# A change to a kernel

A Trainium2 kernel in raw Bass. Each change is traced through the code before it is run; then its result is given, and at the end why.

## The inputs

From the reference program:

~~~python
kernel_name = 'mk_xattn_ffn_d1_seqx_r2_5da952'
~~~

The reference program's inputs, by name, type and shape:

~~~text
x: float32 [16, 512, 512]
ctx_2048: float32 [16, 512, 1024]
mask_BxS2_if0: int32 [16, 512]
L0_xattn_W_in: float32 [512, 512]
L0_xattn_b_in: float32 [512]
L0_xattn_g_res: float32 [512]
L0_xattn_g_init: float32 [1024]
L0_ffn_W_r: float32 [512, 512]
L0_ffn_W_k: float32 [512, 512]
L0_ffn_W_v: float32 [512, 512]
L0_ffn_mu_r: float32 [512]
L0_ffn_mu_k: float32 [512]
~~~

## The kernel

This version passes the check below. Parts that the changes do not touch are left out, as marked.

~~~python
import math
from contextlib import ExitStack
import numpy as np
import concourse.bass as bass
from concourse import mybir
F32 = mybir.dt.float32
F32R = mybir.dt.float32r
BF16 = mybir.dt.bfloat16
I32 = mybir.dt.int32
U32 = mybir.dt.uint32
U8 = mybir.dt.uint8
ALU = mybir.AluOpType
ACT = mybir.ActivationFunctionType
P = 128
# ... lines 15 to 17 left out
RING = 3
class Batch:
    def __init__(self, q, off):
        self.q, self.off = q + off // RING if isinstance(q, int) else q, off
        if isinstance(q, int):
            self.off = off % RING
        self.fixed = isinstance(q, int)
        self.slot = off % RING
    def number(self):
        return self.q * RING + self.off
    def plus(self, n):
        return Batch(self.q, self.off + n)
    def round(self):
        return self.q + self.off // RING
    def exists(self, count):
        return not self.fixed or 0 <= self.number() < count
def reached(eng, semaphore, batch, per_batch, done):
    value = batch.number() * per_batch + done
    if isinstance(value, int) and value <= 0:
        return
    eng.wait_ge(semaphore, value)
# ... lines 39 to 59 left out
def build(nc, x, x_turned, ctx, patch_lens, w_in, b_in, columns, g_init, w_r, w_k, w_v, out):
    B, S, D = x.shape
    DG = ctx.shape[2]
    C = D // P
    T = S // P
# ... lines 65 to 74 left out
    with ExitStack() as stack:
        def sb(name, shape, dt=F32):
            return stack.enter_context(nc.sbuf_tensor(name, shape, dt))
        def sem(name):
            return stack.enter_context(nc.semaphore(name))
        def sems(names):
            return [sem(name) for name in names.split()]
        bank = [stack.enter_context(nc.psum_tensor(f"bank{i}", [P, 512], F32)) for i in range(8)]
# ... lines 83 to 87 left out
        bn_c, mv_c, v_c, rs_c = (sb(f"{n}_c", [P, k]) for n, k in (("bn", 12), ("mv", 2), ("v", 2), ("rs", 1)))
        cols = sb("cols", [P, 5, C])
# ... lines 90 to 94 left out
        wt_hi = [sb(f"w{n}_hi", [P, C, D], F32R) for n in "irkv"]
        wt_lo = [sb(f"w{n}_lo", [P, C, D], F32R) for n in "irkv"]
        WIN, WR, WK, WV = range(4)
        ring = [sb(f"ring{i}", [P, T, D]) for i in range(RING)]
        xt = sb("xt", [P, C, S])
        xt_hi, xt_lo = sb("xt_hi", [P, C, S], F32R), sb("xt_lo", [P, C, S], F32R)
        normed = sb("normed", [P, T, D])
        xk_hi, xk_lo = sb("xk_hi", [P, C, S], F32R), sb("xk_lo", [P, C, S], F32R)
        xr_hi, xr_lo = sb("xr_hi", [P, C, S], F32R), sb("xr_lo", [P, C, S], F32R)
        gate = sb("gate", [P, T, D])
        scratch = sb("scratch", [P, 4, S])
        ctx_rows = sb("ctx_rows", [P, DG])
# ... lines 107 to 110 left out
        g_ctx = sb("g_ctx", [P, D])
# ... lines 112 to 114 left out
        ctx_squared = sb("ctx_squared", [P, DG], BF16)
# ... lines 116 to 126 left out
        counts = normed[:, 0:2, :].rearrange("p a b -> p (a b)").bitcast(BF16).rearrange("p (w n) -> p w n", n=N)
        low_hot = scratch[:, 0:2, :].rearrange("p a b -> p (a b)").bitcast(BF16).rearrange("p (w n) -> p w n", n=N)
        high_hot = scratch[:, 2, :].bitcast(BF16).rearrange("p (h n) -> p h n", n=N)
        limb_sums, shifted = (part(normed[:, 2, :], n, [P, 4, N], I32) for n in (0, 4 * N))
        averages = normed[:, 3, :].rearrange("p (c m) -> p c m", c=C)
        limbs, pairs = part(u, 0, [P, 4, N], BF16), part(u, 2 * N, [P, 2, N], I32)
        place, place_low, place_high = (part(u, n * N, [P, 1, N], I32)[:, 0, :] for n in (4, 5, 6))
        wrapped = u[:, 7 * N:8 * N]
        low_of, high_of = (part(far_scanned, n * N // 2, [P, 1, N], BF16)[:, 0, :] for n in (0, 1))
        marks, marks_so_far, not_first = (part(far_scanned, (n + 1) * B * H16 // 2 - N, [W32, B, H16], BF16) for n in range(3))
# ... lines 137 to 143 stand in the diff
        x_loaded = [sem(f"x_loaded{i}") for i in range(RING)]
        xt_half_loaded, xt_next_loaded, xt_loaded, ctx_loaded = sems("xt_half_loaded xt_next_loaded xt_loaded ctx_loaded")
        table_loaded = sem("table_loaded")
        half_ready, ident_ready, average_ready, counts_ready, decay_ready, decay_hi_ready, decay_lo_ready = sems(
            "half_ready ident_ready average_ready counts_ready decay_ready decay_hi_ready decay_lo_ready")
        zero_ready, ones_ready, upto_ready, minus_ready, shifts_ready, blocks_ready, far_ones_ready, g_ready, mus_ready = sems(
            "zero_ready ones_ready upto_ready minus_ready shifts_ready blocks_ready far_ones_ready g_ready mus_ready")
        s_filled, limbs_ready, limbs_summed, place_step, hots_ready, marks_counted, marks_ready = sems(
            "s_filled limbs_ready limbs_summed place_step hots_ready marks_counted marks_ready")
# ... lines 153 to 155 left out
        w_hi_ready, w_lo_ready = ([sem(f"w{n}_{part}_ready") for n in "irkv"] for part in ("hi", "lo"))
        bn_a_done, mv_a_done, v_a_done, rs_a_done, first_half_read = sems("bn_a_done mv_a_done v_a_done rs_a_done first_half_read")
        xt_hi_ready, xt_lo_ready, proj_done, x2_ready = sems("xt_hi_ready xt_lo_ready proj_done x2_ready")
        ms_c_done, v_c_done, rs_c_done = sems("ms_c_done v_c_done rs_c_done")
# ... lines 160 to 165 left out
        far_carried, far_s, far_copied, far_stored, far_over = sems("far_carried far_s far_copied far_stored far_over")
        bn_b_done, mv_b_done, v_b_done, rs_b_done, yn_ready, yn_turned, yt_ready = sems(
            "bn_b_done mv_b_done v_b_done rs_b_done yn_ready yn_turned yt_ready")
        early_v, early_rs = sems("early_v early_rs")
        carried, mixed, mix_hi_ready, mix_lo_ready = sems("carried mixed mix_hi_ready mix_lo_ready")
        r_done, gate_ready, k_done, relu_ready, square_ready, ka_hi_ready, ka_lo_ready = sems(
            "r_done gate_ready k_done relu_ready square_ready ka_hi_ready ka_lo_ready")
# ... lines 173 to 177 left out
        def tile(t):
            return slice(t * P, (t + 1) * P)
        def is_first(b, n=0):
# ... lines 181 to 186 stand in the diff
            return (xt_hi, xt_lo) if is_last(b) else (xr_hi, xr_lo)
        def scan_bank(b):
            return bank[7 if is_first(b, 1) else SCAN]
        def first_bank(b, t):
            return bank[4 + t if is_first(b) else t]
        def half_tile(h):
            return slice(h * D // 2, (h + 1) * D // 2)
        def half_bank(h, t):
            return bank[(1 - h) * 4 + t]
# ... lines 196 to 206 left out
        def far_earlier(eng, b):
            return 0 if is_first(b) else eng.value_load(far_table[0:1, bass.ds(b.number() + B, 1)], min_val=0, max_val=B - 1)
        block = stack.enter_context(nc.Block())
        @block.sync
        def _(sp):
            def load_w(w, rows):
                sp.dma_start(staged[w][:, :, :], rows.rearrange("(c p) d -> p c d", p=P)).then_inc(w_loaded[w], 16)
            def load_x(b):
                sp.dma_start(ring[b.slot][:, :, :], x_rows[b.number()]).then_inc(x_loaded[b.slot], 16)
# ... lines 216 to 222 stand in the diff
            for c in range(C):
                load_part(staged[WIN], w_in, c, 1, win_loaded[c])
            load_part(xt, x_turned[0], 0, C // 2, xt_half_loaded)
            load_ctx(Batch(0, 0))
            load_part(xt, x_turned[0], C // 2, C // 2, xt_loaded)
            sp.dma_start(g_ctx[:, :], g_init[0:D].partition_broadcast(P)).then_inc(g_ctx_loaded, 16)
            load_x(Batch(0, 0))
# ... lines 230 to 245 stand in the diff
                for n, (k, _) in enumerate(steps_of_scan):
                    if n == 0:
                        reached(sp, u_ready, b, 1, 1)
                    else:
                        reached(sp, earlier_added, since, STEPS, n)
                    of = scanned if n else u
                    sp.dma_start(above[k:k + MOST, :], of[0:MOST, :]).then_inc(earlier_loaded, 16)
                    sp.dma_start(above[k + MOST:P, :], of[MOST:P - k, :]).then_inc(rest_loaded, 16)
            def store_scan(b):
                reached(sp, s_copied, b, 1, 1)
                rows_added(sp, b.plus(-1))
                sp.dma_start(s_rows[0:P, :], scanned[:, :]).then_inc(s_stored, 16)
            def iteration(b):
                new = b.plus(2)
                if new.exists(B) and not is_first(new, 1):
# ... lines 261 to 265 left out
                    if is_first(new, 2):
                        sp.wait_ge(w_lo_ready[WK], C)
                        sp.wait_ge(w_lo_ready[WR], C)
# ... lines 269 to 273 left out
                if b.exists(B):
                    for t in range(T - 1 if is_last(b) else T):
                        reached(sp, out_ready, b, T, t + 1)
                        sp.dma_start(out_rows[b.number(), :, t, :], gate[:, t, :]).then_inc(stored[t], 16)
                if is_last(b):
                    for h in range(2):
                        sp.wait_ge(half_out, h + 1)
                        sp.dma_start(out_rows[LAST, :, T - 1, half_tile(h)],
                                     gate[:, T - 1, half_tile(h)]).then_inc(half_stored[h], 16)
# ... lines 283 to 287 left out
            for t in range(T):
                sp.wait_ge(stored[t], 16 * (B - 1 if t == T - 1 else B))
            for h in range(2):
                sp.wait_ge(half_stored[h], 16)
        @block.gpsimd
        def _(pool):
# ... lines 294 to 298 left out
            nc.gpsimd.memset(average[:, :], 1.0 / D).then_inc(average_ready, 1)
# ... lines 300 to 322 left out
            def root_a(b):
                reached(pool, v_a_done, b, 1, 1)
                reached(pool, x2_ready, b.plus(-1), T, T)
                nc.gpsimd.tensor_tensor(rs_a[:, :, 0], v_a[:, b.slot, :], half[:, :], ALU.pow).then_inc(rs_a_done, 1)
# ... lines 327 to 338 left out
            def root_c(b):
                reached(pool, v_c_done, b, 1, 1)
                reached(pool, u_ready, b.plus(-1), 1, 1)
                nc.gpsimd.tensor_tensor(rs_c[:, :], v_c[:, 1:2], half[:, 0:1], ALU.pow).then_inc(rs_c_done, 1)
            def far(b):
                n = far_count(pool, b)
                with pool.If(n > 0):
                    earlier = far_earlier(pool, b)
                    for c in range(1, T):
                        done = earlier * (T - 1) + c
                        if c == 1:
                            reached(pool, u_ready, b, 1, 1)
                        else:
                            pool.wait_ge(far_u, done - 1)
                        hold(pool, pool_passed)
                        pool.dma_start(ctx_rows[:, :], ctx[b.number(), c * P:(c + 1) * P, :]).then_inc(far_loaded, 16)
                        pool.wait_ge(far_v, done)
                        nc.gpsimd.tensor_tensor(rs_c[:, :], v_c[:, 1:2], half[:, 0:1], ALU.pow).then_inc(far_rs, 1)
                        pool.wait_ge(far_copied, done)
                        hold(pool, pool_passed)
                        pool.dma_start(s_rows[c * P:(c + 1) * P, :],
                                       far_scanned[:, :]).then_inc(far_stored, 16)
                        pool.wait_ge(far_stored, done * 16)
                        hold(pool, pool_passed)
            def add_rows(b, t, rows):
                pool.indirect_dma_start(ring[b.slot][:, t, :], None, s_rows[:, :],
                                        bass.IndirectOffsetOnAxis(ap=rows, axis=0),
                                        compute_op=ALU.add).then_inc(dep_added[t], 16)
            def add_patches(b):
# ... lines 368 to 383 stand in the diff
                if new.exists(B) and not is_first(nxt):
# ... lines 385 to 393 stand in the diff
                    add_patches(new)
            assert len(powers) <= W32
            make_decay()
            make_blocks()
            pool.wait_ge(half_ready, 1)
            root_c(Batch(0, 0))
# ... lines 400 to 405 left out
            far(Batch(0, 0))
            reached(pool, s_stored, Batch(0, 0), 16, 16)
            hold(pool, pool_passed)
            for t in range(T):
                if t == T // 2:
# ... lines 411 to 416 stand in the diff
            def product(where, lhs_hi, lhs_lo, rhs_hi, rhs_lo, start, stop):
                nc.tensor.matmul(where, lhs_hi, rhs_hi, start=start, stop=False)
                nc.tensor.matmul(where, lhs_hi, rhs_lo, start=False, stop=False)
                return nc.tensor.matmul(where, lhs_lo, rhs_hi, start=False, stop=stop)
            def project_tile(b, t, c):
                last = product(first_bank(b, t)[:, :], xt_hi[:, c, tile(t)], xt_lo[:, c, tile(t)],
                               wt_hi[WIN][:, c, :], wt_lo[WIN][:, c, :], c == 0, c == C - 1)
                if c == C - 1:
                    last.then_inc(proj_done, 1)
                elif is_first(b) and c == C // 2 - 1 and t == T - 1:
                    last.then_inc(first_half_read, 1)
# ... lines 428 to 438 left out
            def far(b):
                n = far_count(pe, b)
                with pe.If(n > 0):
                    earlier = far_earlier(pe, b)
                    for c in range(1, T):
                        done = earlier * (T - 1) + c
                        if c > 1:
                            pe.wait_ge(far_copied, done - 1)
                        else:
                            if b.fixed and b.number() < 2:
                                reached(pe, s_copied, b, 1, 1)
                            pe.wait_ge(far_u_lo, earlier * T + 1)
                        product(scan_bank(b)[:, :], decay_hi[:, 1, :], decay_lo[:, 1, :], u_hi[:, :], u_lo[:, :],
                                True, False).then_inc(far_carried, 1)
                        pe.wait_ge(far_u_lo, earlier * T + c + 1)
                        product(scan_bank(b)[:, :], decay_hi[:, 0, :], decay_lo[:, 0, :], u_hi[:, :], u_lo[:, :],
                                False, True).then_inc(far_s, 1)
                    pe.wait_ge(far_copied, earlier * (T - 1) + T - 1)
                    hold(pe, pe_passed)
            def gate_product(b):
# ... lines 459 to 461 left out
                for t, c in order:
                    if c == 0:
                        reached(pe, gated, b.plus(-1), T, t + 1)
                    if t == 0:
                        reached(pe, mix_lo_ready, b, 2 * C, c + 1 + (C if is_last(b) else 0))
                        if is_first(b):
                            pe.wait_ge(w_lo_ready[WR], c + 1)
                    if is_first(b) and c == 0 and t == T - 1:
                        reached(pe, s_copied, b.plus(1), 1, 1)
                    last = product(bank[4 + t][:, :], xr_hi[:, c, tile(t)], xr_lo[:, c, tile(t)],
# ... lines 472 to 481 stand in the diff
                        reached(pe, x2_ready, b.plus(1), T, m + 1)
                    for c in range(C):
                        if m == 0:
                            reached(pe, mix_lo_ready, b, 2 * C, c + 1 + (0 if is_last(b) else C))
                        last = product(bank[m][:, :], wt_hi[WK][:, c, tile(m)], wt_lo[WK][:, c, tile(m)],
                                       xk_hi[:, c, :], xk_lo[:, c, :], c == 0, c == C - 1)
                    last.then_inc(k_done, 1)
            def value_product(b, t, first, last):
                ka_hi, ka_lo = ka(b)
                if first == 0:
                    reached(pe, gate_ready, b, T, t + 1)
                    if is_first(b) and t == 0:
                        pe.wait_ge(w_lo_ready[WV], C)
# ... lines 495 to 509 left out
            def turn(b):
                for t in range(T):
# ... lines 512 to 514 left out
                    for c in range(C):
                        last = nc.tensor.transpose(first_bank(b, t)[:, tile(c)], normed[:, t, c * P:(c + 1) * P],
                                                   ident[:, :])
                    last.then_inc(yn_turned, 1)
# ... lines 519 to 563 left out
            def sum_limbs():
# ... lines 565 to 572 left out
                nc.tensor.matmul(bank[1][:, 0:N], ones[0:1, :], minus_one[:, :], start=False, stop=True).then_inc(limbs_summed, 1)
            def count_marks():
                pe.wait_ge(hots_ready, 2)
                for n in range(B):
                    for t in range(T):
                        last = nc.tensor.matmul(bank[0][0:W32, n * H16:(n + 1) * H16], low_hot[:, :, t * B + n],
                                                high_hot[:, :, t * B + n], start=t == 0, stop=t == T - 1)
                last.then_inc(marks_counted, 1)
# ... lines 581 to 591 left out
            for c in range(C):
                pe.wait_ge(averages_ready, c + 1)
                pe.wait_ge(win_loaded[c], 16)
                last = nc.tensor.matmul(bank[2][:, :], averages[:, c, :], staged[WIN][:, c, :], start=c == 0, stop=c == C - 1)
            last.then_inc(w_averaged, 1)
            count_marks()
            for c in range(C):
                reached(pe, xt_lo_ready, Batch(0, 0), 2, c // 2 + 1)
                pe.wait_ge(w_lo_ready[WIN], c + 1)
# ... lines 601 to 610 left out
        def _(act):
            def copy(to, of):
                return nc.scalar.activation(to, of, ACT.Copy)
            def weight_hi(w, first=0, last=C):
                for c in range(first, last):
                    if w == WIN:
                        act.wait_ge(w_centred, c + 1)
                    else:
                        act.wait_ge(w_loaded[w], 16)
                    copy(wt_hi[w][:, c, :], staged[w][:, c, :]).then_inc(w_hi_ready[w], 1)
# ... lines 621 to 634 left out
            def u_high(b):
                reached(act, u_ready, b, 1, 1)
                reached(act, far_over, b.plus(-1), 1, 1)
                reached(act, s_done, b.plus(-1), 1, 1)
                copy(u_hi[:, :], u[:, :]).then_inc(u_hi_ready, 1)
# ... lines 640 to 646 stand in the diff
                act.dma_start(s_rows[0:P, :], scanned[:, :]).then_inc(s_stored, 16)
            def carry(b, i):
                which, c = mix_row(b, i)
                if i >= 2:
                    reached(act, mixed, b, 2 * C, i - 1)
                nc.scalar.activation(scratch[:, i % 2, :], turned[:, c, 0:S], ACT.Copy,
                                     scale=cols[:, 3 + which, c:c + 1]).then_inc(carried, 1)
            def mix_hi(b, first, last):
                for i in range(first, last):
                    if i == 0:
                        reached(act, yt_ready, b, T, T)
                        if is_first(b):
                            act.wait_ge(mus_ready, 1)
                            act.wait_ge(zero_ready, 1)
                        carry(b, 0)
                    if is_first(b) and i == 0:
                        u_high(b.plus(1))
                    elif i + 1 < 2 * C:
                        carry(b, i + 1)
                    which, c = mix_row(b, i)
                    reached(act, mixed, b, 2 * C, i + 1)
                    if i == 0:
                        reached(act, k_done, b.plus(-1), C, C)
                    if which == 0 and c == 0:
                        reached(act, v_done, b.plus(-1), T, T)
                    copy((xr_hi, xk_hi)[which][:, c, :], scratch[:, 2 + i % 2, :]).then_inc(mix_hi_ready, 1)
                    if is_first(b) and i == 0:
                        carry(b, 1)
            def gates(b):
# ... lines 676 to 683 stand in the diff
                    reached(act, k_done, b, C, m + 1)
                    if m == 0:
                        reached(act, mix_lo_ready, b, 2 * C, 2 * C)
                    if m >= 2:
                        reached(act, ka_lo_ready, b, C, m - 1)
                    nc.scalar.activation(scratch[:, m % 2, :], bank[m][:, :], ACT.Relu).then_inc(relu_ready, 1)
                    reached(act, relu_ready, b, C, m + 1)
                    nc.scalar.activation(scratch[:, 2 + m % 2, :], scratch[:, m % 2, :], ACT.Square).then_inc(square_ready, 1)
                    reached(act, square_ready, b, C, m + 1)
                    copy(ka(b)[0][:, m, :], scratch[:, 2 + m % 2, :]).then_inc(ka_hi_ready, 1)
# ... lines 694 to 700 left out
            def iteration(b):
                nxt, new = b.plus(1), b.plus(2)
                if b.exists(B):
                    if is_last(b):
                        mix_hi(b, C, 2 * C)
                        squares(b)
                        gates(b)
                    elif is_first(b):
# ... lines 709 to 718 stand in the diff
                            squares_c(new)
                        gates(b)
                if is_first(b):
# ... lines 722 to 724 left out
                if new.exists(B) and not is_first(new, 1):
                    x_hi(new, 0)
                    x_hi(new, 1)
                if b.exists(B) and not is_last(b) and not is_first(b) and not is_first(b, 1):
                    squares(b)
                if is_last(nxt):
                    turned_out(nxt)
# ... lines 732 to 738 stand in the diff
            act.dma_start(cols[:, 0:3, :], columns.rearrange("p (n c) -> p n c", c=C)).then_inc(cols_loaded, 16)
            act.wait_ge(average_ready, 1)
            nc.scalar.activation(v_b[:, 0, :], average[:, 0:1], ACT.Sigmoid).then_inc(table_loaded, 1)
            act.wait_ge(cols_loaded, 16)
            for c in range(C):
                nc.scalar.activation(averages[:, c, :], average[:, :], ACT.Copy, scale=cols[:, 0, c:c + 1]).then_inc(averages_ready, 1)
            x_hi(Batch(0, 0), 0)
            weight_hi(WIN, 0, 2)
            squares_c(Batch(0, 0))
# ... lines 748 to 750 left out
            nc.scalar.activation(g_ctx[:, :], g_ctx[:, :], ACT.Copy, scale=input_gain).then_inc(g_ready, 1)
            x_hi(Batch(0, 0), 1)
            u_high(Batch(0, 0))
# ... lines 754 to 760 stand in the diff
            def steps_on(semaphore):
                done = [0]
                def step(instruction):
# ... lines 764 to 767 left out
            def low(to, whole, high):
                return nc.vector.tensor_tensor(to, whole, high, ALU.subtract)
# ... lines 770 to 772 left out
            def scan_out(b):
                reached(dve, s_done, b, 1, 1)
                reached(dve, s_stored, b, 16, 0)
                nc.vector.tensor_tensor(scanned[:, :], scan_bank(b)[:, :], bias[:, :], ALU.add).then_inc(s_copied, 1)
            def x_lo(b, n):
                reached(dve, xt_hi_ready, b, 2, n + 1)
                low(xt_lo[:, 2 * n:2 * n + 2, :], xt_of(b)[:, 2 * n:2 * n + 2, :],
                    f32(xt_hi[:, 2 * n:2 * n + 2, :])).then_inc(xt_lo_ready, 1)
            def weight_lo(w, first=0, last=C):
                for c in range(first, last):
                    dve.wait_ge(w_hi_ready[w], c + 1)
                    low(wt_lo[w][:, c, :], staged[w][:, c, :], f32(wt_hi[w][:, c, :])).then_inc(w_lo_ready[w], 1)
            def add_out(b, t):
                reached(dve, gated, b, T, t + 1)
                nc.vector.tensor_tensor(gate[:, t, :], gate[:, t, :], ring[b.slot][:, t, :], ALU.add).then_inc(out_ready, 1)
            def statistics_a(b, t):
                dve.wait_ge(x_loaded[b.slot], (b.round() + 1) * 16)
                nc.vector.bn_stats(bn_a[:, t, :], ring[b.slot][:, t, :]).then_inc(bn_a_done, 1)
            def stats_a(b, first=0):
                for t in range(first, T):
                    statistics_a(b, t)
                reached(dve, bn_a_done, b, T, T)
                hold(dve, dve_passed)
                for t in range(T):
                    nc.vector.bn_aggr(mv_a[:, t, :], bn_a[:, t, :]).then_inc(mv_a_done, 1)
                reached(dve, mv_a_done, b, T, T)
                nc.vector.tensor_scalar(v_a[:, b.slot, :], mv_a[:, :, 1], 1.0 + RMS_EPS, RMS_EPS * LN_EPS,
                                        ALU.mult, ALU.add).then_inc(v_a_done, 1)
            def stats_c(b):
                reached(dve, ms_c_done, b, 1, 1)
                reached(dve, rs_c_done, b.plus(-1), 1, 1)
                nc.vector.tensor_scalar(v_c[:, 1:2], v_c[:, 0:1], 1.0 / DG, RMS_EPS, ALU.mult, ALU.add).then_inc(v_c_done, 1)
            def scan_input(b):
                reached(dve, rs_c_done, b, 1, 1)
                if b.fixed and b.number() < 3:
# ... lines 808 to 814 stand in the diff
                nc.vector.memset(above[0:steps_of_scan[0][0], :], 0.0).then_inc(head_zeroed, 1)
            def scan_step(b, n):
                since = b.plus(-2)
# ... lines 818 to 825 left out
                nc.vector.scalar_tensor_tensor(scanned[:, :], above[:, :], steps_of_scan[n][1], (scanned if n else u)[:, :],
                                               ALU.mult, ALU.add).then_inc(earlier_added, 1)
            def add_bias(b):
                reached(dve, earlier_added, b.plus(-2), STEPS, STEPS)
                nc.vector.tensor_tensor(scanned[:, :], scanned[:, :], bias[:, :], ALU.add).then_inc(s_copied, 1)
            def far(b):
                n = far_count(dve, b)
                with dve.If(n > 0):
                    earlier = far_earlier(dve, b)
                    if b.fixed and b.number() < 2:
                        reached(dve, s_done, b, 1, 1)
                    nc.vector.tensor_copy(u_hi[:, :], u[:, :]).then_inc(far_u_hi, 1)
                    dve.wait_ge(far_u_hi, earlier * T + 1)
                    low(u_lo[:, :], u[:, :], f32(u_hi[:, :])).then_inc(far_u_lo, 1)
                    dve.wait_ge(far_u_lo, earlier * T + 1)
                    for c in range(1, T):
                        done = earlier * (T - 1) + c
                        dve.wait_ge(far_loaded, done * 16)
                        for h in range(2):
                            nc.vector.bn_stats(bn_c[:, 6 * h:6 * h + 6], ctx_rows[:, h * D:(h + 1) * D]).then_inc(far_bn, 1)
                        dve.wait_ge(far_bn, done * 2)
                        hold(dve, dve_passed)
                        nc.vector.bn_aggr(mv_c[:, :], bn_c[:, :]).then_inc(far_mv, 1)
                        dve.wait_ge(far_mv, done)
                        nc.vector.scalar_tensor_tensor(v_c[:, 0:1], mv_c[:, 0:1], mv_c[:, 0:1], mv_c[:, 1:2],
                                                       ALU.mult, ALU.add).then_inc(far_ms, 1)
                        dve.wait_ge(far_ms, done)
                        nc.vector.tensor_scalar(v_c[:, 1:2], v_c[:, 0:1], RMS_EPS, None, ALU.add).then_inc(far_v, 1)
                        dve.wait_ge(far_rs, done)
                        nc.vector.scalar_tensor_tensor(u[:, :], ctx_rows[:, 0:D], rs_c[:, :], g_ctx[:, :],
                                                       ALU.mult, ALU.mult).then_inc(far_u, 1)
                        dve.wait_ge(far_u, done)
                        dve.wait_ge(far_carried, done)
                        nc.vector.tensor_copy(u_hi[:, :], u[:, :]).then_inc(far_u_hi, 1)
                        dve.wait_ge(far_u_hi, earlier * T + c + 1)
                        low(u_lo[:, :], u[:, :], f32(u_hi[:, :])).then_inc(far_u_lo, 1)
                        dve.wait_ge(far_s, done)
                        if c > 1:
                            dve.wait_ge(far_stored, (done - 1) * 16)
                        nc.vector.tensor_tensor(far_scanned[:, :], scan_bank(b)[:, :], bias[:, :],
                                                ALU.add).then_inc(far_copied, 1)
                    dve.wait_ge(far_copied, earlier * (T - 1) + T - 1)
                    hold(dve, dve_passed)
            def mix(b, i):
                which, c = mix_row(b, i)
                reached(dve, carried, b, 2 * C, i + 1)
                nc.vector.scalar_tensor_tensor(scratch[:, 2 + i % 2, :], turned[:, c, 1:S + 1],
                                               cols[:, 1 + which, c:c + 1], scratch[:, i % 2, :],
                                               ALU.mult, ALU.add).then_inc(mixed, 1)
            def mix_low(b, i):
                which, c = mix_row(b, i)
                reached(dve, mix_hi_ready, b, 2 * C, i + 1)
                hi, lo = ((xr_hi, xr_lo), (xk_hi, xk_lo))[which]
                low(lo[:, c, :], scratch[:, 2 + i % 2, :], f32(hi[:, c, :])).then_inc(mix_lo_ready, 1)
            def mix_next(b, i):
                if i == 0:
                    reached(dve, yt_ready, b, T, T)
                    reached(dve, ka_lo_ready, b.plus(-1), C, C)
                if i >= 2:
                    reached(dve, mix_lo_ready, b, 2 * C, i - 1)
                mix(b, i)
            def mixing(b, first, last):
# ... lines 888 to 894 stand in the diff
            def add_x(b, t):
                reached(dve, proj_done, b, T, t + 1)
                reached(dve, dep_added[t], b, 16, 16)
                if t == 0:
                    reached(dve, rs_a_done, b, 1, 1)
                nc.vector.scalar_tensor_tensor(ring[b.slot][:, t, :], first_bank(b, t)[:, :], rs_a[:, t, :],
                                               ring[b.slot][:, t, :], ALU.mult, ALU.add).then_inc(x2_ready, 1)
            def statistics_b(b, t):
                reached(dve, x2_ready, b, T, t + 1)
                nc.vector.bn_stats(bn_b[:, t, :], ring[b.slot][:, t, :]).then_inc(bn_b_done, 1)
            def stats_b(b, first=0):
# ... lines 906 to 912 left out
                nc.vector.tensor_scalar(v_b[:, :, 0], mv_b[:, :, 1], LN_EPS, None, ALU.add).then_inc(v_b_done, 1)
            def early_stats_b(b):
                dve.wait_ge(bn_b_done, T - 1)
                hold(dve, dve_passed)
                for t in range(T - 1):
                    nc.vector.bn_aggr(mv_b[:, t, :], bn_b[:, t, :]).then_inc(mv_b_done, 1)
                dve.wait_ge(mv_b_done, T - 1)
                nc.vector.tensor_scalar(v_b[:, 0:T - 1, 0], mv_b[:, 0:T - 1, 1], LN_EPS, None, ALU.add).then_inc(early_v, 1)
            def late_stats_b(b):
# ... lines 922 to 925 left out
                nc.vector.tensor_scalar(v_b[:, T - 1:T, 0], mv_b[:, T - 1:T, 1], LN_EPS, None, ALU.add).then_inc(v_b_done, 1)
            def norm_b(b, first=0, last=T):
# ... lines 928 to 932 left out
                for t in range(first, last):
                    nc.vector.tensor_scalar(normed[:, t, :], ring[b.slot][:, t, :], mv_b[:, t, 0:1], rs_b[:, t, :],
                                            ALU.subtract, ALU.mult).then_inc(yn_ready, 1)
            def gating(b, t):
                reached(dve, v_done, b, T, t + 1)
                reached(dve, gate_ready, b, T, t + 1)
                nc.vector.tensor_tensor(gate[:, t, :], bank[4 + t][:, :], gate[:, t, :], ALU.mult).then_inc(gated, 1)
            def half_outs(b, t):
                reached(dve, gate_ready, b, T, t + 1)
                for h in range(2):
                    dve.wait_ge(half_v_done, h + 1)
                    nc.vector.tensor_tensor(gate[:, t, half_tile(h)], half_bank(h, t)[:, half_tile(h)], gate[:, t, half_tile(h)],
                                            ALU.mult).then_inc(half_gated, 1)
                    dve.wait_ge(half_gated, h + 1)
                    nc.vector.tensor_tensor(gate[:, t, half_tile(h)], gate[:, t, half_tile(h)], ring[b.slot][:, t, half_tile(h)],
                                            ALU.add).then_inc(half_out, 1)
            def ka_low(b, m):
                ka_hi, ka_lo = ka(b)
                reached(dve, ka_hi_ready, b, C, m + 1)
                low(ka_lo[:, m, :], scratch[:, 2 + m % 2, :], f32(ka_hi[:, m, :])).then_inc(ka_lo_ready, 1)
# ... lines 953 to 1004 stand in the diff
                    ka_low(b, 1)
                    scan_step(new, 0)
                    ka_low(b, 2)
# ... lines 1008 to 1010 left out
                    stats_a(new)
# ... lines 1012 to 1019 left out
                    dve.sem_inc(far_over, 1)
# ... lines 1021 to 1089 left out
            def centre(c):
                nc.vector.scalar_tensor_tensor(staged[WIN][:, c, :], staged[WIN][:, c, :], cols[:, 0, c:c + 1], bank[2][:, :],
                                               ALU.mult, ALU.subtract).then_inc(w_centred, 1)
# ... lines 1093 to 1111 left out
            def running_marks():
                dve.wait_ge(marks_counted, 1)
# ... lines 1114 to 1117 left out
                nc.vector.tensor_tensor_scan(marks_so_far[:, :, :].rearrange("p b h -> p (b h)"),
                                             not_first[:, :, :].rearrange("p b h -> p (b h)"),
                                             marks[:, :, :].rearrange("p b h -> p (b h)"), 0.0,
                                             ALU.mult, ALU.add).then_inc(marks_summed, 1)
            def patches():
                dve.wait_ge(plugs_done, 1)
                nc.vector.tensor_scalar(patch_of[:, :, :].rearrange("p b t -> p (b t)"), bank[1][:, 4 * N:5 * N], -1.0, 0.0,
                                        ALU.add, ALU.max).then_inc(patches_ready, 1)
# ... lines 1126 to 1152 left out
            weight_lo(WIN, 2, 3)
# ... lines 1154 to 1156 left out
            statistics_a(Batch(0, 0), 0)
            x_lo(Batch(0, 0), 1)
            statistics_a(Batch(0, 0), 1)
# ... lines 1160 to 1169 stand in the diff
_TURNED = {"L0_xattn_W_in", "L0_ffn_W_r", "L0_ffn_W_k", "L0_ffn_W_v"}
def layouts(inputs):
    arrays = {}
# ... lines 1173 to 1194 left out
~~~

## The check

Each version is built for the chip and then run in the instruction-level simulator with its race detector on. The run must end, and the outputs must be finite and agree with the reference within bounds. A version can fail by a data race, a semaphore race, a deadlock, NaN or inf, wrong values, a read of memory that it has not written, or a refusal by the build. The simulator fills memory that was never written with NaN and refuses most reads of bytes that still belong to an earlier tile. The race detector takes semaphore waits and drains, with what follows from them, as order. Queue order serves between TensorE's matmuls and transposes, except in the row-tile case below; on another engine it does not order a compute instruction's write after an earlier compute instruction's read, whatever the distance. It also counts as data races, when nothing orders them, two engines on one PSUM bank and 32-partition quadrant, reads included; two matmuls from different row tiles of one tiling mode into one bank and quadrant; and two Pool instructions in which different Q7 cores both read or both write the same 16 partitions, the cores being counted from each operand's start partition. A wait on an engine's compute instruction covers its earlier compute instructions. Most reads of SBUF or PSUM bytes last written under another tensor's name are refused, padding included.

## Change 1, to the kernel above

~~~diff
--- before.py
+++ after.py
@@ -137,7 +137,7 @@
         lens_bytes = lens[:, :].bitcast(U8).rearrange("p (n k) -> p k n", k=4)
         def f32(ap):
             return ap.bitcast(F32)
-        staged = [gate, xt, ring[2], gate]
+        staged = [gate, xt, ring[2], normed]
         lens_loaded, bias_loaded, g_ctx_loaded, cols_loaded = sems("lens_loaded bias_loaded g_ctx_loaded cols_loaded")
         win_loaded = [sem(f"win_loaded{c}") for c in range(C)]
         w_loaded = [sem(f"w_loaded{i}") for i in range(4)]
@@ -181,6 +181,8 @@
             return b.fixed and b.number() == n
         def xt_of(b):
             return ring[2] if is_first(b, 1) else xt
+        def ctx_of(b):
+            return scratch[:, 2:4, :].rearrange("p a b -> p (a b)") if is_first(b, 1) else ctx_rows
         def is_last(b):
             return b.fixed and b.number() == LAST
         def ka(b):
@@ -216,7 +218,7 @@
             def load_xt(b):
                 sp.dma_start(xt[:, :, :], xt_rows[b.number()]).then_inc(xt_loaded, 16)
             def load_ctx(b):
-                sp.dma_start(ctx_rows[:, :], ctx[b.number(), 0:P, :]).then_inc(ctx_loaded, 16)
+                sp.dma_start(ctx_of(b)[:, :], ctx[b.number(), 0:P, :]).then_inc(ctx_loaded, 16)
             def load_part(to, of, c, width, loaded):
                 sp.dma_start(to[:, c:c + width, :], of.rearrange("(c p) d -> p c d", p=P)[:, c:c + width, :]).then_inc(loaded, 16)
             sp.dma_start(lens[:, :], patch_lens).then_inc(lens_loaded, 16)
@@ -230,16 +232,16 @@
             sp.dma_start(bias[:, :], b_in.partition_broadcast(P)).then_inc(bias_loaded, 16)
             sp.dma_start(s_rows[P:S, :], x[0, P:S, :]).then_inc(s_filled, 16)
             load_part(xt_of(Batch(0, 1)), x_turned[1], 0, C, xt_next_loaded)
+            load_x(Batch(0, 1))
+            sp.wait_ge(marks_counted, 1)
+            load_ctx(Batch(0, 1))
             reached(sp, s_stored, Batch(0, 0), 16, 16)
             reached(sp, xt_lo_ready, Batch(0, 0), 2, 2)
             load_w(WR, w_r)
-            reached(sp, far_over, Batch(0, 0), 1, 1)
             rows_added(sp, Batch(0, 0))
-            load_ctx(Batch(0, 1))
-            load_x(Batch(0, 1))
             reached(sp, xt_lo_ready, Batch(0, 1), 2, 2)
             load_w(WK, w_k)
-            sp.wait_ge(w_lo_ready[WIN], C)
+            reached(sp, yn_turned, Batch(0, 0), T, T)
             load_w(WV, w_v)
             def shift_scan(b):
                 since = b.plus(-2)
@@ -368,16 +370,11 @@
                 rows_added(pool, b.plus(-1))
                 nc.gpsimd.tensor_copy(patch_now[:, :], patch_of[:, bass.ds(b.number(), 1), :].rearrange("p a t -> p (a t)")
                                       ).then_inc(patch_picked, 1)
-                if not is_first(b, 1):
-                    reached(pool, bn_a_done, b, T, T)
+                reached(pool, bn_a_done, b, T, T)
                 reached(pool, s_stored, b, 16, 16)
                 reached(pool, patch_picked, b.plus(-1), 1, 1)
                 hold(pool, pool_passed)
                 for t in range(T):
-                    if is_first(b, 1):
-                        if t == T // 2:
-                            root_a(b)
-                        pool.wait_ge(bn_a_done, T + t + 1)
                     add_rows(b, t, patch_now[:, t:t + 1])
             def iteration(b):
                 nxt, new = b.plus(1), b.plus(2)
@@ -385,9 +382,7 @@
                     root_c(new)
                 if nxt.exists(B):
                     root_b(nxt)
-                if is_first(nxt):
-                    root_c(new)
-                if new.exists(B) and not is_first(nxt):
+                if new.exists(B):
                     root_a(new)
                 if new.exists(B):
                     far(new)
@@ -411,6 +406,7 @@
                     root_a(Batch(0, 0))
                 pool.wait_ge(bn_a_done, t + 1)
                 add_rows(Batch(0, 0), t, patch_of[:, 0, t:t + 1])
+            root_c(Batch(0, 1))
             batches(pool, iteration, B)
         @block.tensor
         def _(pe):
@@ -472,10 +468,23 @@
                                    wt_hi[WR][:, c, :], wt_lo[WR][:, c, :], c == 0, c == C - 1)
                     if c == C - 1:
                         last.then_inc(r_done, 1)
+            def first_key_product(b):
+                for pair in ((0, 1), (2, 3)):
+                    for c in range(C):
+                        pe.wait_ge(w_lo_ready[WK], c + 1)
+                        reached(pe, mix_lo_ready, b, 2 * C, C + c + 1)
+                        for m in pair:
+                            if c == 0:
+                                reached(pe, x2_ready, b.plus(1), T, m + 1)
+                            last = product(bank[m][:, :], wt_hi[WK][:, c, tile(m)], wt_lo[WK][:, c, tile(m)],
+                                           xk_hi[:, c, :], xk_lo[:, c, :], c == 0, c == C - 1)
+                            if c == C - 1:
+                                last.then_inc(k_done, 1)
             def key_product(b):
+                if is_first(b):
+                    first_key_product(b)
+                    return
                 for m in range(C):
-                    if is_first(b):
-                        pe.wait_ge(w_lo_ready[WK], C)
                     if is_last(b):
                         reached(pe, yt_ready, b, T, T)
                     else:
@@ -640,7 +649,7 @@
             def squares_c(b):
                 reached(act, ctx_loaded, b, 16, 16)
                 reached(act, v_c_done, b.plus(-1), 1, 1)
-                nc.scalar.activation(ctx_squared[:, :], ctx_rows[:, :], ACT.Square, accum_out=v_c[:, 0:1]).then_inc(ms_c_done, 1)
+                nc.scalar.activation(ctx_squared[:, :], ctx_of(b)[:, :], ACT.Square, accum_out=v_c[:, 0:1]).then_inc(ms_c_done, 1)
             def store_scan(b):
                 reached(act, s_copied, b, 1, 1)
                 rows_added(act, b.plus(-1))
@@ -676,8 +685,6 @@
                 for t in range(T):
                     reached(act, r_done, b, T, t + 1)
                     reached(act, stored[t], b, 16, 0)
-                    if is_first(b):
-                        act.wait_ge(w_lo_ready[WV], C)
                     nc.scalar.activation(gate[:, t, :], bank[4 + t][:, :], ACT.Sigmoid).then_inc(gate_ready, 1)
             def squares(b):
                 for m in range(C):
@@ -709,10 +716,12 @@
                         mix_hi(b, 0, C)
                         weight_hi(WK)
                         mix_hi(b, C, C + 2)
+                        gates(b)
+                        mix_hi(b, C + 2, C + 3)
+                        weight_hi(WV, 0, 2)
+                        mix_hi(b, C + 3, 2 * C)
                         squares_c(new)
-                        mix_hi(b, C + 2, 2 * C)
-                        weight_hi(WV)
-                        gates(b)
+                        weight_hi(WV, 2, C)
                     else:
                         mix_hi(b, 0, 2 * C)
                         if new.exists(B):
@@ -732,7 +741,7 @@
                     mix_hi(nxt, 0, C)
                 if is_first(nxt):
                     x_hi(new, 1)
-                    squares_c(new)
+                    weight_hi(WR)
                     turned_out(nxt)
                 if nxt.exists(B) and not is_last(nxt) and not is_first(nxt):
                     turned_out(nxt)
@@ -754,7 +763,7 @@
             weight_hi(WIN, 2, 4)
             store_scan(Batch(0, 0))
             x_hi(Batch(0, 1), 0)
-            weight_hi(WR)
+            squares_c(Batch(0, 1))
             batches(act, iteration, B)
         @block.vector
         def _(dve):
@@ -808,7 +817,7 @@
                     reached(dve, u_lo_ready, b.plus(-1), 1, 1)
                 else:
                     reached(dve, earlier_added, b.plus(-3), STEPS, STEPS)
-                nc.vector.scalar_tensor_tensor(u[:, :], ctx_rows[:, 0:D], rs_c[:, :], g_ctx[:, :],
+                nc.vector.scalar_tensor_tensor(u[:, :], ctx_of(b)[:, 0:D], rs_c[:, :], g_ctx[:, :],
                                                ALU.mult, ALU.mult).then_inc(u_ready, 1)
             def clear_head(b):
                 reached(dve, earlier_added, b.plus(-2), STEPS, 0)
@@ -888,7 +897,7 @@
                 whole = (C, 2 * C) if is_last(b) else (2 * C,)
                 for i in range(first, last):
                     mix_next(b, i)
-                    if i >= 1 and i not in whole and not (is_first(b) and i == C):
+                    if i >= 1 and i not in whole:
                         mix_low(b, i - 1)
                 if last in whole:
                     mix_low(b, last - 1)
@@ -953,52 +962,64 @@
             def iteration(b):
                 nxt, new = b.plus(1), b.plus(2)
                 if is_first(nxt):
-                    for t in range(T):
-                        add_x(nxt, t)
-                        statistics_b(nxt, t)
-                        if t == 1:
-                            x_lo(new, 1)
-                        if t == 2:
-                            early_stats_b(nxt)
+                    x_lo(new, 1)
+                    add_x(nxt, 0)
+                    statistics_b(nxt, 0)
+                    add_x(nxt, 1)
+                    statistics_b(nxt, 1)
+                    statistics_a(new, 2)
+                    add_x(nxt, 2)
+                    statistics_b(nxt, 2)
+                    early_stats_b(nxt)
+                    statistics_a(new, 3)
+                    add_x(nxt, 3)
+                    statistics_b(nxt, 3)
                     late_stats_b(nxt)
                     norm_b(nxt, 0, T - 1)
-                    stats_c(new)
                     norm_b(nxt, T - 1, T)
                     scan_input(new)
-                    weight_lo(WR, 0, 2)
+                    weight_lo(WR, 0, 1)
+                    stats_a(new, T)
+                    weight_lo(WR, 1, 2)
                     mix_next(nxt, 0)
                     u_low(new)
                     mix_low(nxt, 0)
+                    mix_next(nxt, 1)
                     scan_out(new)
-                    mix_next(nxt, 1)
                     mix_low(nxt, 1)
+                    mix_next(nxt, 2)
                     weight_lo(WR, 2, 3)
-                    statistics_a(new, 0)
-                    mix_next(nxt, 2)
-                    far(new)
-                    dve.sem_inc(far_over, 1)
                     mix_low(nxt, 2)
-                    statistics_a(new, 1)
                     mix_next(nxt, 3)
                     weight_lo(WR, 3, 4)
                     mix_low(nxt, 3)
-                    stats_a(new, 2)
+                    far(new)
+                    dve.sem_inc(far_over, 1)
                     return
                 if is_first(b):
-                    mixing(b, C, C + 1)
+                    mix_next(b, C)
+                    weight_lo(WK, 0, 1)
+                    mix_low(b, C)
+                    add_x(nxt, 0)
+                    mix_next(b, C + 1)
+                    weight_lo(WK, 1, 2)
+                    mix_low(b, C + 1)
+                    add_x(nxt, 1)
+                    mix_next(b, C + 2)
+                    weight_lo(WK, 2, 3)
+                    mix_low(b, C + 2)
+                    mix_next(b, C + 3)
+                    weight_lo(WK, 3, C)
+                    mix_low(b, C + 3)
+                    weight_lo(WV, 0, 2)
                 elif b.exists(B):
                     mixing(b, C if is_last(b) else 0, 2 * C if is_last(b) else C + 1)
                 if is_first(b):
-                    weight_lo(WK)
-                    add_x(nxt, 0)
-                    mixing(b, C + 1, C + 3)
-                    stats_c(new)
-                    mixing(b, C + 3, 2 * C)
-                    add_x(nxt, 1)
-                    scan_input(new)
-                    weight_lo(WV)
                     add_x(nxt, 2)
                     add_x(nxt, 3)
+                    stats_c(new)
+                    weight_lo(WV, 2, C)
+                    scan_input(new)
                     clear_head(new)
                     stats_b(nxt)
                     ka_low(b, 0)
@@ -1160,10 +1181,13 @@
             statistics_a(Batch(0, 0), 2)
             weight_lo(WIN, 3, 4)
             stats_a(Batch(0, 0), 3)
+            x_lo(Batch(0, 1), 0)
+            nc.vector.tensor_scalar(cols[:, 3:5, :], cols[:, 1:3, :], -1.0, 1.0, ALU.mult, ALU.add).then_inc(mus_ready, 1)
+            statistics_a(Batch(0, 1), 0)
+            statistics_a(Batch(0, 1), 1)
+            stats_c(Batch(0, 1))
             far(Batch(0, 0))
             dve.sem_inc(far_over, 1)
-            x_lo(Batch(0, 1), 0)
-            nc.vector.tensor_scalar(cols[:, 3:5, :], cols[:, 1:3, :], -1.0, 1.0, ALU.mult, ALU.add).then_inc(mus_ready, 1)
             batches(dve, iteration, B)
 _INS = ["x", "ctx_2048", "mask_BxS2_if0", "L0_xattn_W_in", "L0_xattn_b_in", "L0_xattn_g_res", "L0_xattn_g_init",
         "L0_ffn_W_r", "L0_ffn_W_k", "L0_ffn_W_v"]
~~~

### Trace

1. The diff in order:
   - `staged[WV]` moves from `gate` to `normed`.
   - `ctx_of` puts batch 1's context in `scratch[:, 2:4, :]`.
   - `load_ctx` uses `ctx_of`.
   - SP issues `load_x(1)` and `load_ctx(1)` earlier, after `marks_counted`; WV now waits for `yn_turned`.
   - Pool `add_patches` loses its batch-1 special case.
   - Pool `iteration` drops one `root_c` and widens `root_a`.
   - `root_c(Batch(0, 1))` moves to the Pool preamble.
   - PE gains `first_key_product`.
   - ACT `squares_c` uses `ctx_of`; `gates` loses a WV wait.
   - ACT reorders `gates`, `mix_hi`, `weight_hi` and `squares_c`.
   - DVE `scan_input` uses `ctx_of`; `mixing` loses an exception.
   - DVE `iteration` and preamble are reordered.

2. WV in `normed`. Who still reads `normed` when the DMA lands? PE transposes `normed[:, t, ...]` and increments `yn_turned` per tile, and SP waits for T = 4. The norms precede those transposes. The early `counts` and `averages` views belong to preamble work ahead of the turn. The next writer is `norm_b(1)`. DVE runs both `weight_lo(WV, ...)` pieces before `stats_b(1)`, whose `v_b_done` leads to Pool's root and back to `norm_b`. Each `weight_lo` waits for `w_hi_ready`, so ACT's reads are covered too. The interior of `root_b` and `norm_b` is left out; the semaphore names give that chain.

3. `gate` is still WIN's staging. Can ACT's `Sigmoid` overwrite it while DVE reads? `gates(0)` waits for `r_done`; PE issued that after waiting for `mix_lo_ready`, a DVE increment later than `weight_lo(WIN, 3, 4)`. ACT's own WIN reads precede the DVE subtraction through `w_hi_ready`. The removed WV wait protected only the old placement.

4. Shape of `ctx_of(1)`: two scratch rows of S = 512 give 1024 fp32, and `DG` is two halves of D = 512. The slices `[:, :]` and `[:, 0:D]` fit. `high_hot` lives in `scratch[:, 2, :]`; its last PE readers raise `marks_counted`, for which SP waits before the DMA. All accesses use the `scratch` name.

5. When does scratch row 2 get overwritten? DVE `scan_input(1)` reads row 2, and `mix_next(0, 0)` writes it. Queue order does not serve on DVE. Between them stands `stats_a(new, T)`, with no loop trips, which issues four `bn_aggr` and waits for `mv_a_done` at 8. Those come after `scan_input`, so the wait covers its read. ACT's square read is ordered by `ms_c_done`, `v_c_done`, `rs_c_done` before `scan_input`.

6. `ctx_loaded` is shared by batches 0 and 1. Could `squares_c(0)`, waiting for 16, meet increments from batch 1's DMA? On SP, between `load_ctx(Batch(0, 0))` and `load_ctx(Batch(0, 1))`, the only printed wait is `marks_counted`. The removed wait was `far_over`, and `s_stored(0)` also used to come first; both imply that ctx 0 had landed. The Trainium skill's DMA page says two DMAs in flight on one semaphore can fill each other's count. `marks_counted` follows `hots_ready` and, on PE, `w_averaged`. ACT reaches `squares_c(0)` after `weight_hi(WIN, 0, 2)`, itself behind `w_centred`. Whether DVE consumes `ms_c_done(0)` before raising `hots_ready` lies in left-out lines 1126 to 1152. The printed lines neither close this nor prove the overlap.

7. `v_c` beside `far(0)`. DVE now runs `stats_c(1)`, writing `v_c[:, 1:2]`, before `far(0)`; Pool runs `root_c(1)` after its `far(0)`. If `n > 0` for batch 0, DVE's far path writes `v_c[:, 1:2]` again, and `root_c(1)` would take that value. With `n = 0` nothing is overwritten. `far_count` and the drawn lengths are left out, so the branch is open; it concerns rows past 128 patches.

8. Batch 1's statistics. `statistics_a(1, 0)` rewrites `bn_a[:, 0, :]` after batch 0's `bn_aggr`, but `stats_a(0, 3)` waits for `mv_a_done` at 4 first. The counts run 5, 6 in the preamble and 7, 8 in iteration -1; `stats_a(1, T)` waits for 8. `mv_a` is rewritten after `add_x(0, 0)` waited for `rs_a_done`, which follows Pool's `v_a_done` wait. Pool `add_patches(1)` waits for `bn_a_done` at 8 before accumulating into `ring[1]`, so no `bn_stats` read overlaps it.

9. Pool order: `root_c(1)` needs `v_c_done` 2 and `u_ready` 1, both on DVE before iteration -1. Then `root_b(0)` and `root_a(1)` follow; `root_a(1)` needs `v_a_done` 2 and `x2_ready` 4, and DVE reaches those without needing `root_a(1)`. `scan_input(1)` needs `rs_c_done` 2, already raised.

10. `first_key_product`: the first pair visits c = 0, m = 0 and 1, waiting for `w_lo_ready[WK]` 1, `mix_lo_ready` 5, and `x2_ready` 5 then 6. DVE issues `add_x(1, 0)` and `add_x(1, 1)` among its mixes. The last trip, c = 3, raises `k_done` 1 and 2. The second pair waits for `x2_ready` 7 and 8, also without any key result. Each m has its own bank, so `start` in one bank leaves another's bits alone, as the Trainium skill's PSUM page states per bank and quadrant.

11. ACT against DVE in iteration 0: `mix_hi(0, C + 1)` waits for `mixed` 6, behind `add_x(1, 0)`. `gates` needs only `r_done` 1 to 4, fed by mixes 0 to 3 and WR. `mix_hi(C + 2)` then follows `add_x(1, 1)`. WV pieces 0 and 1 precede `mix_hi(C + 3)`; DVE asks for them after `mix_low(C + 3)`. `squares_c(2)` precedes WV pieces 2 and 3, matching `stats_c(2)` then `weight_lo(WV, 2, C)`. No cycle appears.

12. The mix scratch pairing: `mix_next(0, 2)` waits for `mix_lo_ready` 1, and `mix_next(0, C)` waits for 3. Each explicit `mix_low(i)` comes before the `mix_next(i + 2)` that reuses its row.

13. Weighing: the shared `ctx_loaded` count of step 6 is the riskiest place, with a semaphore race as the leading alternative, then the conditional `v_c` overwrite of step 7. Neither is certain from printed lines. The riskiest new memory access, `scan_input(1)`'s read of scratch row 2, is closed by the `mv_a_done` wait in `stats_a(new, T)`. The forecast is a narrow pass.

Verdict before the run: it passes the check (chance of passing: 54 in 100).

### Result

The version failed with a semaphore race.

~~~text
SemaphoreRace: SP (I-67) increments semaphore 118:ctx_loaded from 16 to 32 and is not ordered after Activation (I-3782)'s wait for it >= 16, which can be met by SP (I-58) (incremented it to 16) and also by this update: on hardware the wait may pass after either.
~~~

## Trying a fix

Step 6 found it: nothing orders SP I-67, raising ctx_loaded from 16 to 32, behind Activation I-3782's wait for 16, which SP I-58 should meet. SP must wait for ms_c_done 1. Dropping far_over also exposed step 7's v_c; squares_c(1) and stats_c(1) must follow far(0).

~~~diff
--- before.py
+++ after.py
@@ -235,4 +235,5 @@
             load_x(Batch(0, 1))
             sp.wait_ge(marks_counted, 1)
+            reached(sp, ms_c_done, Batch(0, 0), 1, 1)
             load_ctx(Batch(0, 1))
             reached(sp, s_stored, Batch(0, 0), 16, 16)
@@ -764,4 +765,5 @@
             store_scan(Batch(0, 0))
             x_hi(Batch(0, 1), 0)
+            reached(act, far_over, Batch(0, 0), 1, 1)
             squares_c(Batch(0, 1))
             batches(act, iteration, B)
@@ -1186,7 +1188,7 @@
             statistics_a(Batch(0, 1), 0)
             statistics_a(Batch(0, 1), 1)
-            stats_c(Batch(0, 1))
             far(Batch(0, 0))
             dve.sem_inc(far_over, 1)
+            stats_c(Batch(0, 1))
             batches(dve, iteration, B)
 _INS = ["x", "ctx_2048", "mask_BxS2_if0", "L0_xattn_W_in", "L0_xattn_b_in", "L0_xattn_g_res", "L0_xattn_g_init",
~~~

squares_c(0) raises ms_c_done only after its wait, so the second load follows that wait. It needs nothing that SP issues later. The far_over wait on ACT follows x_hi(1, 0), which DVE needs before far(0), and stats_c(1) now comes after far_over, so no cycle shows. The remaining risk is a second fault in left-out lines, such as the waits before load_ctx(2), or one hidden by the first stop. Chance of passing: 72 in 100.

The patched version passed the check.

The passing run confirms the ordering cure; the patched version was not run on a chip. The `v_c` hunks were not tested alone, and matter only where batch 0's `n > 0`, which is unseen. The try's "Dropping far_over also exposed step 7's v_c" is wrong for change 1: the change's own DVE reorder put `stats_c(1)` before `far(0)`, and its wait for `ms_c_done` 2 puts `squares_c(1)` before `far(0)` as well. The ACT wait is needed because the patch moves `stats_c(1)` behind `far(0)`. Given up: `squares_c(1)` ahead of `far(0)`, and the second context load beside `squares_c(0)`. An SP wait for `ctx_loaded` 16 would also mend the count.

## Why change 1 failed

The deciding rule is the check's: an increment that a wait did not count is safe when ordered after that wait, or after the increments that it counted. The second context load was ordered after neither. Before the change `s_stored(0)` gave that order, since batch 0's scan depends on its squares. A chip could then square stale rows of `ctx_rows` if the transfers overlap; not run.

The trace in hindsight. Step 6 found the pair, the shared semaphore and the removed waits, then said that the printed lines "neither close this nor prove the overlap", and step 13 forecast "a narrow pass". The overlap need not be proved: the check asks for order, and none was printed to SP's second increment from ACT's wait or from the first load's count of 16. The report shows that the left-out lines which step 6 names do not give it either. Step 6's `w_averaged` leads through `w_centred` forward to `squares_c(Batch(0, 0))`, not back from it. PE's `count_marks()` has one printed wait of its own, for `hots_ready`, and PE's printed waits just before it are for `averages_ready` and `win_loaded`.

Step 1 misreads one line: it puts both early loads "after `marks_counted`", but `load_x(Batch(0, 1))` stands before `sp.wait_ge(marks_counted, 1)`. The verdict does not rest on this.

Step 7 suspects `v_c[:, 1:2]`. In the same branch `far(0)` also writes `v_c[:, 0:1]`, the target of ACT's `accum_out` in `squares_c(1)`. In change 1 that second write does no harm, since `stats_c(1)` has waited for those squares and read them before `far(0)`. The patched version orders the writes of `squares_c(1)` and `stats_c(1)` after `far(0)`; with `n` unseen, its pass does not show whether the branch ran.

To carry over. When a DMA that shares a completion semaphore with an earlier DMA is issued earlier, check that some wait before it follows from the consumer having passed its wait for the earlier count, or from the earlier count having been reached.
